# A change to a kernel

A Trainium2 kernel in raw Bass. Each change is traced through the code before it is run; then its result is given, and at the end why.

## The inputs

From the reference program:

~~~python
kernel_name = 'mk_flamingo_gated_d2_seqx_r8_eb2b2c'
~~~

The reference program's inputs, by name, type and shape:

~~~text
x: float32 [32, 128, 128]
ctx_1024: float32 [32, 77, 128]
mask_SxS2_bk1: bool [128, 77]
g_xattn: float32 [2]
g_ffn: float32 [2]
L0_xattn_w_q: float32 [128, 128]
L0_xattn_w_k: float32 [128, 128]
L0_xattn_w_v: float32 [128, 128]
L0_ffn_Wg: float32 [128, 8]
L0_ffn_W1: float32 [8, 128, 256]
L0_ffn_b1: float32 [8, 256]
L0_ffn_W2: float32 [8, 256, 128]
L0_ffn_b2: float32 [8, 128]
L1_xattn_wq: float32 [128, 128]
L1_xattn_bq: float32 [128]
L1_xattn_wk: float32 [128, 128]
L1_xattn_bk: float32 [128]
L1_xattn_wv: float32 [128, 128]
L1_xattn_bv: float32 [128]
L1_xattn_wo: float32 [128, 128]
L1_xattn_bo: float32 [128]
L1_ffn_W_gate_router: float32 [128, 8]
L1_ffn_expert_bias: float32 [8]
L1_ffn_Wg: float32 [8, 128, 96]
L1_ffn_Wu: float32 [8, 128, 96]
L1_ffn_Wd: float32 [8, 96, 128]
L1_ffn_Wg_s: float32 [128, 96]
L1_ffn_Wu_s: float32 [128, 96]
L1_ffn_Wd_s: float32 [96, 128]
~~~

## The kernel

This version passes the check below. Parts that the changes do not touch are left out, as marked.

~~~python
from contextlib import ExitStack
import concourse.bass as bass
from concourse import mybir
F32 = mybir.dt.float32
F32R = mybir.dt.float32r
BF16 = mybir.dt.bfloat16
F16 = mybir.dt.float16
U8 = mybir.dt.uint8
ALU = mybir.AluOpType
ACT = mybir.ActivationFunctionType
AX = mybir.AxisListType
P = 128
D = 128
NB = 32
TG = 4
NG = NB // TG
GT = TG * P
# ... lines 18 to 20 left out
E = 8
HC = 2
F1 = 96
FC = 7
# ... lines 25 to 35 left out
class Group:
    def __init__(self, i, c):
        self.i, self.c, self.parity = i, c, c % 2
    def at(self, n, k):
        return n * self.c + k if self.i is None else self.i * (2 * n) + (n * self.c + k)
    def pair(self, n, k):
        return n * (self.c // 2) + k if self.i is None else self.i * n + (n * (self.c // 2) + k)
    def tiles(self):
        return bass.ds(self.at(TG, 0), TG)
    def tile(self, t):
        return bass.ds(self.at(TG, t), 1)
    def cols(self, n):
        return bass.ds(self.at(n, 0), n)
def pipeline(eng, step, after_first=None):
    step(Group(None, 0), None, None)
    if after_first:
        after_first()
    step(Group(None, 1), Group(None, 0), None)
    with eng.Fori(0, (NG - 2) // 2) as i:
        step(Group(i, 2), Group(i, 1), Group(i, 0))
        step(Group(i, 3), Group(i, 2), Group(i, 1))
    step(None, Group(None, NG - 1), Group(None, NG - 2))
    step(None, None, Group(None, NG - 1))
class Link:
    def __init__(self, eng, sem, g, n):
        self.eng, self.sem, self.g, self.n, self.k = eng, sem, g, n, 0
    def __call__(self, ins, wait=None):
# ... lines 63 to 79 left out
def flamingo_kernel(nc, x, ctxT, mask, gates, ident_in, rank_in, weights, wq0, wk0, wv0T,
# ... lines 81 to 83 left out
    def sb(name, shape, dt=F32):
        return scope[0].enter_context(nc.sbuf_tensor(name, shape, dt))
# ... lines 86 to 89 left out
    def sem(name):
        return ctx.enter_context(nc.semaphore(name))
    with ctx:
        psum = ctx.enter_context(nc.psum_tensor("psum", [P, 8, 512], F32))
        bank = [psum[:, i, :] for i in range(8)]
# ... lines 95 to 98 left out
        sc_h = sb("sc_h", [P, NB, E], F32R)
        sc_l = sb("sc_l", [P, NB, E], F32R)
# ... lines 101 to 119 left out
        sel0 = wpart("sel0")[0].rearrange("p (e c) -> p e c", e=E)
# ... lines 121 to 142 left out
        lt_s = sb("lt_s", [P, 2, GT])
        ss = sb("ss", [P, 2, TG, P])
        st = sb("st", [P, 2, GT], F32R)
# ... lines 146 to 166 left out
        first = [
# ... lines 168 to 175 left out
        sp_parts, act_parts, dve_parts, pe_parts, pool_parts = [], [], [], [], []
# ... lines 177 to 185 left out
        class LayerNorm:
            def __init__(self, name, t_bank, bufs, to_split=True, dst=None):
# ... lines 188 to 193 left out
                self.lo_done = sem(f"{name}_low_done")
# ... lines 195 to 197 left out
            def dve_stats(self, v, g):
                st, m, _, _, _ = self.bufs
# ... lines 200 to 222 left out
            def pool_norm(self, q, g):
                _, m, _, rs, xo = self.bufs
                p = g.parity
                q.tensor_tensor(xo[:, p], x_all[:, g.tiles(), :],
                                m[:, p, :, 0:1].broadcast_to([P, TG, D]), ALU.subtract).then_inc(self.centred, 1)
                q.wait_ge(self.rstd_ready, g.at(1, 1))
                q.wait_ge(self.centred, g.at(1, 1))
                q.tensor_tensor(xo[:, p], xo[:, p], rs[:, p, :].unsqueeze(2).broadcast_to([P, TG, D]),
                                ALU.mult).then_inc(self.xn_ready, 1)
# ... lines 232 to 237 left out
            def act_high(self, a, g):
                a.wait_ge(self.t_ready, g.at(1, 1))
                if self.split:
                    o = xh[:, g.cols(1), :]
                    a.activation(o, self.bank.rearrange("p (a c) -> p a c", a=1), ACT.Copy).then_inc(self.hi_done, 1)
                else:
                    a.activation(self.dst[:, g.parity, :], self.bank, ACT.Copy).then_inc(self.hi_done, 1)
            def dve_low(self, v, g):
                v.wait_ge(self.hi_done, g.at(1, 1))
                v.tensor_tensor(xl[:, g.cols(1), :], self.bank.rearrange("p (a c) -> p a c", a=1),
                                xh[:, g.cols(1), :].bitcast(F32), ALU.subtract).then_inc(self.lo_done, 1)
        class RouterLogits:
# ... lines 250 to 255 left out
            def pe_product(self, pe, g):
                pe.wait_ge(self.ln.lo_done, g.at(1, 1))
# ... lines 258 to 262 left out
            def act_copy(self, a, g):
                a.wait_ge(self.lt_ready, g.at(1, 1))
                a.activation(lt_s[:, g.parity, :], self.lt_bank, ACT.Copy).then_inc(self.lt_copied, 1)
# ... lines 266 to 279 left out
        def sp_x(sp, g):
            xv = x.rearrange("b p d -> p b d")
            sp.dma_start(x_all[:, g * TG:(g + 1) * TG, :], xv[:, g * TG:(g + 1) * TG, :]).then_inc(s_x[g % 2], 16)
        def sp_setup(sp):
            for dst, src in first:
                sp.dma_start(dst, src).then_inc(s_first, 16)
            sp_x(sp, 0)
        sp_parts.append(sp_setup)
        def pool_setup(q):
            q.memset(half_neg[:], -0.5).then_inc(s_pool, 1)
            q.memset(ss[:], 0.0).then_inc(s_pool, 1)
# ... lines 291 to 295 left out
        def act_setup(a):
            a.wait_ge(s_first, 16 * len(first))
            a.activation(tg[:], gate_in[:], ACT.Tanh).then_inc(s_tanh, 1)
            a.wait_ge(s_m0, 1)
            a.activation(w_m0[:], bank[0][:, 0:P], ACT.Copy).then_inc(s_m0e, 1)
            a.wait_ge(s_dvec, 1)
        act_parts.append(act_setup)
        def pe_setup(pe):
            pe.wait_ge(s_first, 16 * len(first))
# ... lines 305 to 307 left out
        def dve_setup_late(v):
# ... lines 309 to 320 left out
            v.tensor_scalar(exp_scale[:], some_key[:], -float(DH) ** -0.5, float(DH) ** -0.5, ALU.mult,
                            ALU.add).then_inc(s_dve_setup, 1)
        def act_setup_late(a):
            a.wait_ge(s_m0, 2)
            a.activation(bo_all[:], bank[5][:, 0:P], ACT.Copy, scale=tg[:, 1:2]).then_inc(s_m0e, 1)
# ... lines 326 to 329 left out
        def act_split(a_, a):
            a_.wait_ge(s_dma[a.parity], a.pair(16, 16))
            a_.activation(w_hi[:, a.cols(WPIECE)], stage[:, a.parity, :], ACT.Copy).then_inc(s_split_hi, 1)
# ... lines 333 to 359 left out
        def sp_a(sp):
            for g in range(NG):
                if g >= 2:
                    sp.wait_ge(a_v_ready, g - 1)
                sp.dma_start(ctxg[:, g % 2, :], ctxT[:, g * GK:(g + 1) * GK]).then_inc(a_ctx[g % 2], 16)
                if g + 1 < NG:
                    if g >= 1:
                        sp.wait_ge(ln0.stats_ready, g)
                    sp_x(sp, g + 1)
                if g == 2:
                    for dst, src in small:
                        sp.dma_start(dst, src).then_inc(s_small, 16)
                if g >= 2:
                    sp.wait_ge(s_split, g - 1)
                sp.dma_start(stage[:, g % 2, :], weights[:, g * WPIECE:(g + 1) * WPIECE]).then_inc(s_dma[g % 2], 16)
        sp_parts.append(sp_a)
        def pool_a(q):
            def step(a, m, t):
                if t:
                    ln1.pool_rstd(q, t)
                if a:
                    ln0.pool_rstd(q, a)
                    pool_split(q, a)
            pipeline(q, step)
        pool_parts.append(pool_a)
        def pe_a(pe):
            def step(a, m, t):
# ... lines 387 to 396 left out
                if a:
                    p = a.parity
                    first = a.i is None and a.c == 0
                    pe.wait_ge(a_ctx[p], a.pair(16, 16))
# ... lines 401 to 440 left out
        def act_a(a_):
            def step(a, m, t):
                if a:
                    p = a.parity
                    a_.wait_ge(a_k_ready, a.at(1, 1))
                    a_.activation(A["k0"][:, p, :], bank[1][:, 0:GK], ACT.Copy).then_inc(a_k_done, 1)
                    a_.wait_ge(a_v_ready, a.at(1, 1))
                    a_.activation(A["v0"][:, p, :], bank[2][0:S2, :], ACT.Copy).then_inc(a_v_done, 1)
                if m:
                    p = m.parity
                    a_.wait_ge(a_sub, m.at(1, 1))
                    a_.activation(A["pr"][:, p, :, :], A["sm"][:, p, :, :], ACT.Exp,
                                  bias=zero_col[:, 0:1], scale=float(D) ** -0.5).then_inc(a_exp, 1)
                    a_.wait_ge(a_pt_ready, m.at(1, 1))
                    a_.activation(A["pt"][:, p, :], bank[4][0:S2, :], ACT.Copy).then_inc(a_pt_done, 1)
                if a:
                    act_split(a_, a)
                if t:
                    ln1.act_high(a_, t)
                if a:
                    ln0.act_high(a_, a)
                if t:
                    lg0.act_copy(a_, t)
                    if not m:
                        act_setup_late(a_)
                        Route(0, HEAD, rt_tail).act_ratio(a_)
            pipeline(a_, step)
        act_parts.append(act_a)
        def dve_a(v):
            route = Route(0, HEAD, route_buffers(stage[:].rearrange("p a c -> p (a c)")))
            def step(a, m, t):
# ... lines 472 to 481 left out
                if m:
# ... lines 483 to 487 left out
                    v.tensor_tensor(A["sm"][:, p, :, :], s,
                                    A["mx"][:, p, :].unsqueeze(2).broadcast_to([P, TG, S2]), ALU.subtract).then_inc(a_sub, 1)
                if a:
                    wait_apart(v, s_x[a.parity], a.pair(16, 16))
                    ln0.dve_stats(v, a)
                if t:
                    ln1.dve_norm(v, t)
                    if not m:
# ... lines 496 to 498 left out
                        route.first(v)
                if a:
                    if not (a.i is None and a.c < 2):
                        v.wait_ge(ln0.t_ready, a.at(1, -1))
                    ln0.dve_norm(v, a)
                if m:
# ... lines 505 to 507 left out
                    link(v.tensor_reduce(A["rs"][:, p, :], A["pr"][:, p, :, :], AX.X, ALU.add))
                    link(v.reciprocal(A["ri"][:, p, :], A["rs"][:, p, :]))
                    if m.i is None and m.c == 0:
                        v.wait_ge(s_tanh, 1)
                    v.tensor_scalar(A["rg"][:, p, :], A["ri"][:, p, :], tg[:, 0:1], None, ALU.mult).then_inc(a_rg, 1)
# ... lines 513 to 520 left out
            pipeline(v, step)
        dve_parts.append(dve_a)
# ... lines 523 to 527 left out
        class Route:
            links = exps = asks = rounds = 0
            def __init__(self, layer, tiles, rt):
                self.layer, self.tiles, self.rt = layer, tiles, rt
                self.n = tiles.stop - tiles.start
                self.r1 = {n: r1[n][:, tiles] for n in r1}
# ... lines 534 to 537 left out
            def bc(self, t):
                return t.unsqueeze(2).broadcast_to([P, self.n, E])
            def pick_part(self, v, k, values, best, onehot):
                rt, r1, link = self.rt, self.r1, self.link
                rankb = rank[:].unsqueeze(1).broadcast_to([P, self.n, E])
                if k == 0:
                    link(v, v.tensor_reduce(best, values, AX.X, ALU.max))
                    link(v, v.tensor_tensor(rt["pick"][:], values, self.bc(best), ALU.is_ge))
                if k == 1:
                    link(v, v.tensor_tensor(rt["tmp"][:], rt["pick"][:], rankb, ALU.mult))
                    link(v, v.tensor_reduce(r1["c"], rt["tmp"][:], AX.X, ALU.max))
                if k == 2:
                    link(v, v.tensor_tensor(onehot, rt["tmp"][:], self.bc(r1["c"]), ALU.is_equal))
# ... lines 551 to 553 left out
            def act_sigmoid(self, a):
                a.activation(self.rt["wt"][:], logits[:, self.tiles, :], ACT.Exp, bias=zero_col[:, 0:1],
# ... lines 556 to 560 left out
            def first(self, v):
                rt, r1, link = self.rt, self.r1, self.link
                if self.layer == 0:
                    self.values = logits[:, self.tiles, :]
                else:
                    Route.exps += 1
                    v.wait_ge(s_re, Route.exps)
                    link(v, v.tensor_scalar(rt["tmp"][:], rt["wt"][:], 1.0, None, ALU.add))
                    link(v, v.reciprocal(rt["sig"][:], rt["tmp"][:]))
                    link(v, v.tensor_tensor(rt["val"][:], rt["sig"][:],
                                            eb1[:].unsqueeze(1).broadcast_to([P, self.n, E]), ALU.add))
                    self.values = rt["val"][:]
                self.pick(v, self.values, r1["m"], rt["first"][:])
# ... lines 574 to 579 left out
            def mask_first(self, v):
                rt = self.rt
                self.link(v, v.scalar_tensor_tensor(out=rt["wt"][:], in0=rt["first"][:], scalar=TAKEN,
                                                    in1=self.values, op0=ALU.mult, op1=ALU.add))
# ... lines 584 to 586 left out
            def shares(self, v):
# ... lines 588 to 590 left out
                link(v, v.tensor_scalar(r1["m"], r1["e"], 1.0, None, ALU.add))
                link(v, v.reciprocal(r1["w1"], r1["m"]))
                link(v, v.tensor_tensor(r1["w2"], r1["e"], r1["w1"], ALU.mult))
# ... lines 594 to 597 left out
            def split(self, v):
                rt, r1, link, bc = self.rt, self.r1, self.link, self.bc
                if self.layer == 0:
                    v.tensor_tensor(rt["pick"][:], rt["first"][:], bc(r1["w1"]), ALU.mult)
                    link(v, v.tensor_tensor(rt["tmp"][:], rt["second"][:], bc(r1["w2"]), ALU.mult))
                    link(v, v.tensor_tensor(rt["wt"][:], rt["pick"][:], rt["tmp"][:], ALU.add))
                else:
                    link(v, v.tensor_tensor(rt["pick"][:], rt["first"][:], rt["second"][:], ALU.add))
                    link(v, v.tensor_tensor(rt["tmp"][:], rt["pick"][:], rt["sig"][:], ALU.mult))
                    link(v, v.tensor_reduce(r1["d"], rt["tmp"][:], AX.X, ALU.add))
                    link(v, v.tensor_scalar(r1["m"], r1["d"], EPS_ROUTE, None, ALU.add))
                    link(v, v.reciprocal(r1["w1"], r1["m"]))
                    link(v, v.tensor_tensor(rt["wt"][:], rt["tmp"][:], bc(r1["w1"]), ALU.mult))
                gate = tg[:, 2 + self.layer:3 + self.layer]
                link(v, v.tensor_scalar(rt["pick"][:], rt["wt"][:], gate, None, ALU.mult))
                link(v, v.tensor_copy(sc_h[:, self.tiles, :], rt["pick"][:]))
                Route.rounds += 1
                v.tensor_tensor(sc_l[:, self.tiles, :], rt["pick"][:], sc_h[:, self.tiles, :].bitcast(F32),
                                ALU.subtract).then_inc(s_route, 1)
                v.wait_ge(s_route, Route.rounds)
            def all(self, v):
                self.first(v)
# ... lines 620 to 628 stand in the diff
                self.ss_ready = sem(f"{name}_weights_placed")
                self.ss_chain = sem(f"{name}_weights_chain")
                self.st_ready = sem(f"{name}_weights_transposed")
                self.st_done = sem(f"{name}_weights_copied")
                self.z_ready = sem(f"{name}_hidden_ready")
                self.z_read = sem(f"{name}_hidden_read")
                self.bc_ready = sem(f"{name}_spread_ready")
                self.scaled = sem(f"{name}_hidden_scaled")
                self.hi_done = sem(f"{name}_hidden_high")
                self.lo_done = sem(f"{name}_hidden_low")
# ... lines 639 to 642 left out
            def first(self, g):
                return g.i is None and g.c == 0
            def before(self, eng, s, g, k, back):
                if g.i is None and self.n * g.c + k - back < 0:
                    return
                eng.wait_ge(s, g.at(self.n, k - back + 1))
            def prev(self, m, t, k, back=1):
                return (m, k - back) if k >= back else (t, self.n + k - back)
            def dve_place(self, v, a):
                p = a.parity
# ... lines 653 to 659 stand in the diff
                    ins = pe.transpose(misc[:, b * P:(b + 1) * P], ss[:, a.parity, b, :], ident[:])
# ... lines 661 to 666 stand in the diff
                self.before(a_, self.used, g, k, 2)
                q = (self.n * g.c + k) % 2
                a_.activation(*self.high(q), ACT.Copy).then_inc(self.hi_done, 1)
            def dve_low(self, v, g, k):
                self.before(v, self.hi_done, g, k, 0)
                q = (self.n * g.c + k) % 2
                o, i0, i1 = self.low(q)
                v.tensor_tensor(o, i0, i1, ALU.subtract).then_inc(self.lo_done, 1)
            def act_y(self, a_, t, ybank):
                a_.wait_ge(self.used, t.at(self.n, self.n))
                a_.activation(self.y[:, t.parity, :], ybank, ACT.Copy).then_inc(self.y_done, 1)
            def pe_y(self, pe, t, misc):
                pe.wait_ge(self.y_done, t.at(1, 1))
                for b in range(TG):
                    ins = pe.transpose(misc[:, b * P:(b + 1) * P], self.y[:, t.parity, b * P:(b + 1) * P], ident[:])
                ins.then_inc(self.yt_ready, 1)
            def dve_residual(self, v, t, misc):
                v.wait_ge(self.yt_ready, t.at(1, 1))
                xt = x_all[:, t.tiles(), :]
                v.tensor_tensor(xt, misc.rearrange("p (b c) -> p b c", b=TG), xt, ALU.add).then_inc(self.res, 1)
# ... lines 687 to 692 stand in the diff
        ln2 = LayerNorm("b_ln", MISC, (stats, mv, vpe, rstd, xn))
# ... lines 694 to 699 stand in the diff
            def hidden_of(g, e):
                q = e % 2
                h, l = xh[:, g.cols(1), :], xl[:, g.cols(1), :]
                xb.before(pe, xb.z_read, g, e, 2)
                for c in range(HC):
                    o = Z[q][c].rearrange("p (a c) -> p a c", a=1)
                    ins = product3(pe, o, w1s(w1h, e, c), w1s(w1l, e, c), h, l)
                ins.then_inc(xb.z_ready, 1)
            def up(g, e):
                q = e % 2
                if not (xb.first(g) and e < 2):
# ... lines 711 to 718 stand in the diff
                    if not xb.first(g):
                        pe.wait_ge(xb.y_done, g.at(1, 0))
                    pe.matmul(Y, b2h, st[:, g.parity, :], start=True, stop=False)
                    pe.matmul(Y, b2l, st[:, g.parity, :], start=False, stop=False)
                xb.before(pe, xb.lo_done, g, e, 0)
                for c in range(HC):
                    ins = product3(pe, Y, w1s(w2h, e, c), w1s(w2l, e, c), Bb["hh"][:, q, c, :], Bb["hl"][:, q, c, :],
                                   start=False, stop=(e == E - 1 and c == HC - 1))
# ... lines 727 to 729 left out
            def y_back(a, m, t):
                if a:
                    pe.wait_ge(xb.st_done, a.at(1, 1))
                elif m:
                    c_prepare["read"](pe)
                else:
                    pe.wait_ge(ln2.lo_done, t.at(1, 0))
                xb.pe_y(pe, t, MISC)
            def step(a, m, t):
                for e in range(E if m else LAG):
                    if m:
                        up(m, e)
                    if m and e == (4 if a else 5) and t:
                        y_back(a, m, t)
                    g, k = xb.prev(m, t, e, LAG)
                    if g:
                        down(g, k)
                    if m and not a and e in (0, 2):
                        c_prepare["pe"](pe, e // 2)
                    if m and e == 2 and a:
                        place(a)
                    if m and e == 7 and t:
                        ln2.pe_transpose(pe, t)
                if not m:
                    if a:
                        pe.wait_ge(ln0.hi_done, NG)
                        pe.wait_ge(a_k_done, NG)
                        pe.wait_ge(a_v_done, NG)
                        pe.wait_ge(a_sub, NG)
                        hidden_of(a, 0)
                        hidden_of(a, 1)
                        place(a)
                    if t:
                        y_back(a, m, t)
                        c_prepare["pe"](pe, 2)
                        ln2.pe_transpose(pe, t)
            pipeline(pe, step)
        pe_parts.append(pe_b)
        def act_b(a_):
            tail = Route(0, TAIL, rt_tail)
# ... lines 770 to 776 stand in the diff
            def step(a, m, t):
                if m:
                    for e in range(E):
                        if e == LAG and t:
                            xb.act_y(a_, t, Y)
                        relu(m, e)
                        g, k = xb.prev(m, t, e)
                        if g:
                            xb.act_high(a_, g, k)
                        if xb.first(m) and e == 6:
                            tail.act_ratio(a_)
                        if not a and e in (1, 3):
                            c_prepare["act"](a_, e // 2)
                        if e == 3 and a:
                            xb.act_place(a_, a, MISC)
                        if e == 7 and t:
                            ln2.act_high(a_, t)
                else:
                    if a:
                        xb.act_place(a_, a, MISC)
                    if t:
                        xb.act_high(a_, t, E - 1)
                        xb.act_y(a_, t, Y)
                        ln2.act_high(a_, t)
                        c_prepare["act"](a_, 2)
            pipeline(a_, step)
        act_parts.append(act_b)
        def dve_b(v):
            tail = Route(0, TAIL, rt_tail)
            def route_last(e):
# ... lines 807 to 809 left out
                first = tail.values, tail.r1["m"], rt_tail["first"][:]
                second = rt_tail["wt"][:], tail.r1["m2"], rt_tail["second"][:]
                if e < 3:
                    tail.pick_part(v, e, *first)
# ... lines 814 to 816 left out
                    tail.pick_part(v, e - 3, *second)
                if e == 5:
                    tail.difference(v)
                if e == 6:
                    tail.shares(v)
                if e == 7:
                    tail.split(v)
            v.wait_ge(s_pool, 2)
# ... lines 825 to 834 stand in the diff
            def step(a, m, t):
                if m:
                    for e in range(E):
                        scale(m, e)
                        g, k = xb.prev(m, t, e)
                        if g:
                            low(g, k)
                        if e == 0 and a:
                            xb.dve_place(v, a)
                        if xb.first(m):
                            route_last(e)
                        if not a and e in (1, 3):
                            c_prepare["dve"](v, e // 2)
                        if e == (4 if a else 5) and t:
                            xb.dve_residual(v, t, MISC)
                            ln2.dve_stats(v, t)
                        if e == (5 if a else 6) and t:
                            ln2.dve_norm(v, t)
                        if e == 7 and t:
                            ln2.dve_low(v, t)
                else:
                    if a:
                        xb.dve_place(v, a)
                    if t:
                        low(t, E - 1)
                        xb.dve_residual(v, t, MISC)
                        ln2.dve_stats(v, t)
                        ln2.dve_norm(v, t)
                        ln2.dve_low(v, t)
            pipeline(v, step)
        dve_parts.append(dve_b)
        def pool_b(q):
            def step(a, m, t):
                if t:
                    ln2.pool_rstd(q, t)
            pipeline(q, step, lambda: c_prepare["pool"](q))
        pool_parts.append(pool_b)
# ... lines 872 to 877 left out
        s0, s1_ = WCOL["sel0"][0], WCOL["sel1"][0]
        q_later = w_hi[:, s0:s0 + 2 * GT].rearrange("p (a t) -> p a t", a=2)
        q_first = w_lo[:, s0:s0 + 2 * GT].rearrange("p (a t) -> p a t", a=2)
        khl = w_lo[:, s1_:s1_ + 2 * GK].rearrange("p (a t) -> p a t", a=2)
        qs = w_hi[:, w1_0:w1_0 + 2 * NC4 * GT].rearrange("p (a c t) -> p a c t", a=2, c=NC4)
        q_dram = nc.dram_tensor("c_q_spread", [2, P, 2, GT], F32).ap()
        k_dram = nc.dram_tensor("c_k_spread", [2, P, 2, GK], F32).ap()
# ... lines 885 to 889 left out
        ot = sb("c_ot", [P, GT])
# ... lines 891 to 910 left out
        def qhl(a):
            return q_first if a.i is None and a.c == 0 else q_later
# ... lines 913 to 915 left out
        def prep_bank(a, u):
            return (bank[7], bank[7], bank[0])[u] if a.i is None and a.c == 0 else bank[5]
        ln3 = LayerNorm("c_ln", M1, (stats, mv, vpe, rstd, xn))
        lg1 = RouterLogits("c_router", ln3, wg1h, wg1l, M1, M1)
        def before(eng, s, n, g, k, back=0, wait=None):
            if g.i is None and n * g.c + k - back < 0:
                return
            if wait:
                wait(eng, s, g.at(n, k - back + 1))
            else:
                eng.wait_ge(s, g.at(n, k - back + 1))
        def lagged(m, t, k):
# ... lines 928 to 939 stand in the diff
                sp.dma_start(k_dram[p], khl.bitcast(F32)).then_inc(k_spread[p], 16)
            def place_keys(a):
                p = a.parity
                if a.i is None and a.c < 2:
                    sp.wait_ge(kb_zero, a.c + 1)
                sp.wait_ge(k_spread[p], a.pair(16, 16))
                for s, part in enumerate((0, 1, 0)):
                    for j in range(HQ):
                        r = 32 * s + DH * j
                        src = k_dram[p, :, part, :].rearrange("(c j d) k -> j d c k", c=NC4, j=HQ)[j]
                        sp.dma_start(kb[p][r:r + DH, :, j, :, :].rearrange("d c b k -> d c (b k)").bitcast(F32), src).then_inc(qk_in[p], 16)
            def spread_queries(a):
                p = a.parity
                before(sp, u_read, NU, a, 1)
                sp.dma_start(q_dram[p], qhl(a).bitcast(F32)).then_inc(q_spread[p], 16)
            def place_queries(a):
                p = a.parity
                sp.wait_ge(q_spread[p], a.pair(16, 16))
                if a.i is None and a.c == 0:
                    sp.wait_ge(xb.used, NG * E)
                for s, part in enumerate((0, 0, 1)):
# ... lines 961 to 968 stand in the diff
                    place_queries(a)
            pipeline(sp, step)
        sp_parts.append(sp_c)
        def pe_c(pe, early_only=False):
            def prepare(a, u):
                o = prep_bank(a, u)
                if u == 0:
                    before(pe, v_copied, 1, a, 0, 1)
                    pe.wait_ge(c_ctx[a.parity], a.pair(16, 16))
                    ins = pe.matmul(o[:, 0:GK], wk1[:], ctxg[:, a.parity, :], start=True, stop=True)
                else:
                    if o is bank[5]:
# ... lines 981 to 984 left out
            def prepare_values(a):
                before(pe, u_read, NU, a, 0 if a.i is None and a.c == 0 else 1)
# ... lines 987 to 990 left out
            def scores(m, h):
                b = h // 2
                before(pe, s1_sub, NHALF, m, h, 1)
                if h == 0:
                    pe.wait_ge(qk_in[m.parity], m.pair(240, 240))
                    if m.i is None and m.c == 0:
                        pe.wait_ge(v_copied, 1)
                for k in range(2):
                    c = (h % 2) * 2 + k
                    o = bank[k][:, 0:GK]
                    pe.matmul(o, ident_bf[:], mask_bf[:].unsqueeze(1).broadcast_to([P, HQ, SK]), start=True, stop=False)
# ... lines 1002 to 1012 left out
            def values(g, k):
                b = k // 2
                before(pe, pt_done, NQ, g, 2 * k + 1)
                if k % 2 == 0:
                    before(pe, o_read, TG, g, b, 1)
                    if b == 0:
                        pe.wait_ge(v_copied, g.at(1, 1))
                        if g.i is None and g.c == 0:
# ... lines 1021 to 1043 left out
            def early(*units):
                for u in units:
                    if u == 0:
                        pe.wait_ge(ln2.lo_done, NG - 2)
# ... lines 1048 to 1051 left out
                    if u < NU:
                        prepare(Group(None, 0), u)
                    else:
                        prepare_values(Group(None, 0))
            if early_only:
                return early
            def step(a, m, t):
                for i in range(NQ):
                    g, q = lagged(m, t, i - 10)
                    if g and q % NC4 == 0:
                        out_back(g, q // NC4)
                    g, q = lagged(m, t, i - 5)
                    if g and q % 2 == 1:
                        values(g, q // 2)
                    if t and i == 8:
                        turn_out(t)
                    g, q = lagged(m, t, i - 3)
                    if g:
                        transpose(g, q)
                    if m and i % 2 == 1 and i < NQ - 1:
                        scores(m, (i + 1) // 2)
                    if a and i == NQ - 1:
                        scores(a, 0)
                    if a and m and i in (0, 3):
                        prepare(a, i // 3)
                    if a and m and i == 6:
                        prepare_values(a)
                    if t and i == 9:
                        project(t)
                    if t and i == 13:
                        ln3.pe_transpose(pe, t)
                    if t and i == 14:
                        lg1.pe_product(pe, t)
                    if t and i == 15:
                        lg1.pe_transpose(pe, t)
            pe.wait_ge(ln2.lo_done, NG)
            pipeline(pe, step)
        pe_parts.append(pe_c)
        def act_c(a_, early_only=False):
            def prepare(a, u):
                w = (GK, GT)[u]
# ... lines 1093 to 1095 left out
            def prepare_values(a):
                before(a_, v_ready, 1, a, 0)
                before(a_, pv_used, NHALF, a, NHALF - 1, 2 * NHALF)
                if a.i is None and a.c == 0:
# ... lines 1100 to 1104 left out
            def copy(g, q):
                before(a_, t1_ready, NQ, g, q)
                before(a_, pv_used, NHALF, g, q // 2, 2)
                a_.activation(pt[:, q % NC4, :], bank[2 + q % 2][0:S2, :], ACT.Copy).then_inc(pt_done, 1)
# ... lines 1109 to 1119 left out
            if early_only:
                return early
            def step(a, m, t):
                if t and not m:
                    a_.wait_ge(lg1.lg_copied, NG - 1)
                    Route(1, HEAD, route_buffers_c()).act_sigmoid(a_)
                for i in range(NQ):
                    if m and i % 2 == 1:
                        exp(m, i // 2)
                    if t and i == 8:
                        a_.wait_ge(ot_ready, t.at(1, 1))
                        a_.activation(ot[:], M1, ACT.Copy).then_inc(ot_done, 1)
                    g, q = lagged(m, t, i - 3)
                    if g:
                        copy(g, q)
                    if a and m and i in (1, 4):
                        prepare(a, i // 3)
                    if a and m and i == 7:
                        prepare_values(a)
                    if t and i == 13:
                        ln3.act_high(a_, t)
                    if t and i == 15:
                        lg1.act_copy(a_, t)
            pipeline(a_, step)
        act_parts.append(act_c)
        def dve_c(v, early_only=False):
            route = Route(1, HEAD, route_buffers_c())
            def prepare(a, u):
                w = (GK, GT)[u]
                hl = (khl, qhl(a))[u]
                before(v, u_act, NU, a, u)
                v.scalar_tensor_tensor(out=hl[:, 1, :], in0=prep_bank(a, u)[:, 0:w], scalar=(bk1, bq1)[u][:, 0:1],
                                       in1=hl[:, 0, :].bitcast(F32), op0=ALU.add, op1=ALU.subtract).then_inc(u_read, 1)
# ... lines 1153 to 1159 left out
            def shift(m, h):
# ... lines 1161 to 1163 left out
                v.tensor_tensor(sm1[:, h % 2, :, :].rearrange("p (k j) s -> p k j s", k=2), s,
                                mm.unsqueeze(3).broadcast_to([P, 2, HQ, S2]), ALU.subtract).then_inc(s1_sub, 1)
# ... lines 1166 to 1177 left out
            def divide(g, b):
                before(v, o_inv, TG, g, b)
                o = on[:, b, :].rearrange("p (c r j d) -> p c r j d", c=2, r=2, j=HQ)
                for r in range(2):
                    ins = v.tensor_tensor(o[:, :, r], back()[:, :, :, r, 0:DH],
                                          oi[:, r].unsqueeze(3).broadcast_to([P, 2, HQ, DH]), ALU.mult)
                ins.then_inc(o_done, 1)
            def residual(t):
                wait_apart(v, c_bias, t.at(1, 1))
                v.wait_ge(wo_ready, t.at(1, 1))
                xt = x_all[:, t.tiles(), :].rearrange("p b d -> p (b d)")
                v.scalar_tensor_tensor(out=xt, in0=M1, scalar=tg[:, 1:2], in1=xt,
                                       op0=ALU.mult, op1=ALU.add).then_inc(c_res, 1)
                wait_apart(v, c_res, t.at(1, 1))
            def early(*units):
                for u in units:
                    prepare(Group(None, 0), u)
            if early_only:
                return early
            def step(a, m, t):
                for i in range(NQ):
# ... lines 1199 to 1212 left out
                    if t and not m and i == 8:
                        route.first(v)
# ... lines 1215 to 1226 left out
            pipeline(v, step)
        dve_parts.append(dve_c)
        def pool_c(q_):
# ... lines 1230 to 1236 left out
            q_.wait_ge(ln2.lo_done, NG)
# ... lines 1238 to 1240 left out
            def add_bias(t):
                xt = x_all[:, t.tiles(), :]
                q_.tensor_tensor(xt, xt, bo_all[:].unsqueeze(1).broadcast_to([P, TG, D]), ALU.add).then_inc(c_bias, 1)
            def step(a, m, t):
                if t:
                    add_bias(t)
                    ln3.pool_rstd(q_, t)
                    ln3.pool_norm(q_, t)
            pipeline(q_, step)
        pool_parts.append(pool_c)
        def pool_clear(q_):
# ... lines 1252 to 1257 stand in the diff
        c_prepare["dve"] = lambda v, *units: dve_c(v, early_only=True)(*units)
        new_scope()
        B = dict(hr=sb("d_hr", [P, 2, HC, GT]), hs=sb("d_hs", [P, 2, 1, GT]),
                 hh=sb("d_hh", [P, 2, 1, GT], F32R), hl=sb("d_hl", [P, 2, 1, GT], F32R),
                 y=sb("d_y", [P, 2, GT]))
        xd = ExpertPass("d", FC, B["y"])
        sg = B["hr"]
        d_silu, d_mul = sem("d_silu_done"), sem("d_product_done")
        xd.high = lambda q: (B["hh"][:, q, 0, :], B["hs"][:, q, 0, :])
        xd.low = lambda q: (B["hl"][:, q, 0, :], B["hs"][:, q, 0, :], B["hh"][:, q, 0, :].bitcast(F32))
        def gus(w, k, c):
            return w[:, (k * FC + c) * P:(k * FC + c + 1) * P]
        def pe_d(pe):
            pe.wait_ge(ln3.lo_done, NG)
            def up(g, e):
# ... lines 1273 to 1281 left out
                xd.before(pe, xd.scaled, g, e, 2)
                pe.matmul(SBC[q], sel1[:, e, :], st[:, g.parity, :], start=True, stop=True).then_inc(xd.bc_ready, 1)
            def down(g, e):
                q = (FC * g.c + e) % 2
                if e == 0 and not xd.first(g):
                    pe.wait_ge(xd.y_done, g.at(1, 0))
                xd.before(pe, xd.lo_done, g, e, 0)
                product3(pe, Y, wdh[:, e * P:(e + 1) * P], wdl[:, e * P:(e + 1) * P], B["hh"][:, q, 0, :],
                         B["hl"][:, q, 0, :], start=(e == 0), stop=(e == FC - 1)).then_inc(xd.used, 1)
            def place(a):
                xd.pe_place(pe, a, MISC)
            def y_back(a, t):
                if a:
                    pe.wait_ge(xd.st_done, a.at(1, 1))
                elif not xd.first(t):
                    pe.wait_ge(xd.res, t.at(1, 0))
                xd.pe_y(pe, t, MISC)
            def step(a, m, t):
                for e in range(FC if m else LAG):
                    if m:
                        up(m, e)
                    g, k = xd.prev(m, t, e, LAG)
                    if g:
                        down(g, k)
                    if m and e == 2 and a:
                        place(a)
                    if m and e == 5 and t:
                        y_back(a, t)
                if not m:
                    if a:
                        place(a)
                    if t:
                        y_back(a, t)
            pipeline(pe, step)
        pe_parts.append(pe_d)
        def act_d(a_):
# ... lines 1318 to 1326 left out
            def step(a, m, t):
                if m:
                    for e in range(FC):
                        if e == LAG and t:
                            xd.act_y(a_, t, Y)
                        silu(m, e)
                        g, k = xd.prev(m, t, e)
                        if g:
                            xd.act_high(a_, g, k)
                        if e == 3 and a:
                            xd.act_place(a_, a, MISC)
                else:
                    if t:
                        xd.act_high(a_, t, FC - 1)
                        xd.act_y(a_, t, Y)
                    if a:
                        xd.act_place(a_, a, MISC)
            pipeline(a_, step, route_last)
        act_parts.append(act_d)
        def dve_d(v):
# ... lines 1347 to 1351 left out
            v.tensor_copy(ss[:, :, :, E:E + 1].rearrange("p a b c -> p (a b) c"),
                          sg_gate_h[:].bitcast(F32).unsqueeze(1).broadcast_to([P, 2 * TG, 1]))
            v.tensor_copy(ss[:, :, :, 32 + E:33 + E].rearrange("p a b c -> p (a b) c"),
                          sg_gate_l[:].bitcast(F32).unsqueeze(1).broadcast_to([P, 2 * TG, 1]))
            def mul(g, e):
                q = (FC * g.c + e) % 2
                xd.before(v, d_silu, g, e, 0)
                v.tensor_tensor(sg[:, q, 1, :], sg[:, q, 0, :], Z[q][1], ALU.mult).then_inc(d_mul, 1)
            def scale(g, e):
                q = (FC * g.c + e) % 2
                xd.before(v, d_mul, g, e, 0)
                xd.before(v, xd.bc_ready, g, e, 0)
                xd.before(v, xd.lo_done, g, e, 2)
                v.tensor_tensor(B["hs"][:, q, 0, :], sg[:, q, 1, :], SBC[q], ALU.mult).then_inc(xd.scaled, 1)
# ... lines 1366 to 1368 left out
            def step(a, m, t):
                if m:
                    for e in range(FC):
                        mul(m, e)
                        g, k = xd.prev(m, t, e)
                        if g:
                            low(g, k)
                        scale(m, e)
                        if e == 0 and a:
                            xd.dve_place(v, a)
                        if xd.first(m) and e in (1, 3, 5):
                            (tail.first, tail.second, tail.weights)[e // 2](v)
                        if e == 6 and t:
                            xd.dve_residual(v, t, MISC)
                else:
                    if a:
                        xd.dve_place(v, a)
                    if t:
                        low(t, FC - 1)
                        xd.dve_residual(v, t, MISC)
            pipeline(v, step)
        dve_parts.append(dve_d)
        def sp_d(sp):
            ov = out.rearrange("b p d -> p b d")
            with sp.Fori(0, NG // 2) as i:
                for c in range(2):
                    g = Group(i, c)
                    sp.wait_ge(xd.res, g.at(1, 1))
                    sp.dma_start(ov[:, g.tiles(), :], x_all[:, g.tiles(), :]).then_inc(s_out[c], 16)
            for c in range(2):
                sp.wait_ge(s_out[c], 16 * (NG // 2))
# ... lines 1400 to 1422 left out
def kernel(**inputs):
# ... lines 1424 to 1457 left out
    sel0, sel1 = z(P, E, P), z(P, FC, P)
# ... lines 1459 to 1485 left out
~~~

## The check

Each version is built for the chip and then run in the instruction-level simulator with its race detector on. The run must end, and the outputs must be finite and agree with the reference within bounds. A version can fail by a data race, a semaphore race, a deadlock, NaN or inf, wrong values, a read of memory that it has not written, or a refusal by the build. The simulator fills memory that was never written with NaN and refuses most reads of bytes that still belong to an earlier tile.

## Change 1, to the kernel above

~~~diff
--- before.py
+++ after.py
@@ -620,9 +620,11 @@
                 self.second(v)
                 self.weights(v)
         new_scope()
-        B = dict(hr=sb("b_hr", [P, 2, HC, GT]), hs=sb("b_hs", [P, 2, HC, GT]),
+        SLOTS = 4
+        b_hr = sb("b_hr", [P, 2, HC, GT])
+        B = dict(hr=b_hr, hs=b_hr,
                  hh=sb("b_hh", [P, 2, HC, GT], F32R), hl=sb("b_hl", [P, 2, HC, GT], F32R),
-                 y=sb("b_y", [P, 2, GT]))
+                 y=sb("b_y", [P, 2, GT]), bc=sb("b_bc", [P, SLOTS, GT]))
         class ExpertPass:
             def __init__(self, name, n, y):
                 self.n, self.y = n, y
@@ -653,7 +655,9 @@
                 if not (a.i is None and a.c < 2):
                     v.wait_ge(self.st_ready, a.at(1, -1))
                 v.tensor_copy(ss[:, p, :, 0:E], sc_h[:, a.tiles(), :].bitcast(F32))
-                v.tensor_copy(ss[:, p, :, 32:32 + E], sc_l[:, a.tiles(), :].bitcast(F32)).then_inc(self.ss_ready, 1)
+                v.tensor_copy(ss[:, p, :, 32:32 + E], sc_l[:, a.tiles(), :].bitcast(F32))
+                v.tensor_tensor(ss[:, p, :, 64:64 + E], sc_h[:, a.tiles(), :].bitcast(F32),
+                                sc_l[:, a.tiles(), :].bitcast(F32), ALU.add).then_inc(self.ss_ready, 1)
             def pe_place(self, pe, a, misc):
                 pe.wait_ge(self.ss_ready, a.at(1, 1))
                 for b in range(TG):
@@ -661,6 +665,8 @@
                 ins.then_inc(self.st_ready, 1)
             def act_place(self, a_, a, misc):
                 a_.wait_ge(self.st_ready, a.at(1, 1))
+                if self is xb and not self.first(a):
+                    a_.activation(lt_s[64:64 + E, a.parity, :], misc[64:64 + E], ACT.Copy).then_inc(self.rows_done, 1)
                 a_.activation(st[:, a.parity, :], misc, ACT.Copy).then_inc(self.st_done, 1)
             def act_high(self, a_, g, k):
                 self.before(a_, self.scaled, g, k, 0)
@@ -687,6 +693,9 @@
                 wait_apart(v, self.res, t.at(1, 1))
         Z, SBC, Y, MISC = [bank[0:2], bank[2:4]], [bank[4], bank[5]], bank[6], bank[7]
         xb = ExpertPass("b", E, B["y"])
+        xb.rows_done, xb.rows_out = sem("b_rows_copied"), [sem("b_rows_stored0"), sem("b_rows_stored1")]
+        xb.spread_in = [sem(f"b_spread_loaded{i}") for i in range(SLOTS)]
+        xb.rows_dram = nc.dram_tensor("b_rows", [2, E, GT], F32).ap()
         Bb = B
         xb.high = lambda q: (Bb["hh"][:, q, :, :], Bb["hs"][:, q, :, :])
         xb.low = lambda q: (Bb["hl"][:, q, :, :], Bb["hs"][:, q, :, :], Bb["hh"][:, q, :, :].bitcast(F32))
@@ -694,6 +703,25 @@
         def w1s(w, e, c):
             return w[:, (e * HC + c) * P:(e * HC + c + 1) * P]
         c_prepare = {}
+        def sp_b(sp):
+            c_prepare["sp"](sp)
+            def step(a, m, t):
+                if not a or xb.first(a):
+                    return
+                p = a.parity
+                sp.wait_ge(xb.rows_done, a.at(1, 0))
+                sp.dma_start(xb.rows_dram[p, 0:4, :], lt_s[64:68, p, :]).then_inc(xb.rows_out[p], 16)
+                xb.before(sp, xb.scaled, a, 0, SLOTS)
+                sp.dma_start(xb.rows_dram[p, 4:E, :], lt_s[68:64 + E, p, :]).then_inc(xb.rows_out[p], 16)
+                for e in range(E):
+                    if e == 0:
+                        sp.wait_ge(xb.rows_out[p], a.pair(32, 32 * p))
+                    else:
+                        xb.before(sp, xb.scaled, a, e, SLOTS)
+                    sp.dma_start(Bb["bc"][:, e % SLOTS, :],
+                                 xb.rows_dram[p, e:e + 1, :].broadcast_to([P, GT])).then_inc(xb.spread_in[e % SLOTS], 16)
+            pipeline(sp, step)
+        sp_parts.append(sp_b)
         def pe_b(pe):
             pe.wait_ge(s_split, NG)
             pe.wait_ge(ln1.lo_done, NG)
@@ -711,8 +739,9 @@
                     hidden_of(g, e)
                 if e == 0:
                     pe.wait_ge(xb.st_done, g.at(1, 1))
-                xb.before(pe, xb.scaled, g, e, 2)
-                pe.matmul(SBC[q], sel0[:, e, :], st[:, g.parity, :], start=True, stop=True).then_inc(xb.bc_ready, 1)
+                if xb.first(g):
+                    xb.before(pe, xb.scaled, g, e, 2)
+                    pe.matmul(SBC[q], sel0[:, e, :], st[:, g.parity, :], start=True, stop=True).then_inc(xb.bc_ready, 1)
             def down(g, e):
                 q = e % 2
                 if e == 0:
@@ -770,7 +799,7 @@
             def relu(g, e):
                 q = e % 2
                 xb.before(a_, xb.z_ready, g, e, 0)
-                xb.before(a_, xb.scaled, g, e, 2)
+                xb.before(a_, xb.lo_done, g, e, 2)
                 for c in range(HC):
                     ins = a_.activation(Bb["hr"][:, q, c, :], Z[q][c], ACT.Relu, bias=b1s[:, e, c:c + 1])
                 ins.then_inc(xb.z_read, 1)
@@ -825,10 +854,14 @@
             def scale(g, e):
                 q = e % 2
                 xb.before(v, xb.z_read, g, e, 0)
-                xb.before(v, xb.bc_ready, g, e, 0)
-                xb.before(v, xb.lo_done, g, e, 2)
+                if xb.first(g):
+                    xb.before(v, xb.bc_ready, g, e, 0)
+                    spread = SBC[q]
+                else:
+                    v.wait_ge(xb.spread_in[e % SLOTS], g.at(32, 16 * (e // SLOTS + 1) - 32))
+                    spread = Bb["bc"][:, e % SLOTS, :]
                 v.tensor_tensor(Bb["hs"][:, q, :, :], Bb["hr"][:, q, :, :],
-                                SBC[q].unsqueeze(1).broadcast_to([P, HC, GT]), ALU.mult).then_inc(xb.scaled, 1)
+                                spread.unsqueeze(1).broadcast_to([P, HC, GT]), ALU.mult).then_inc(xb.scaled, 1)
             def low(g, k):
                 xb.before(v, xb.used, g, k, 2)
                 xb.dve_low(v, g, k)
@@ -928,12 +961,15 @@
             return (m, k) if k >= 0 else (t, NQ + k)
         def route_buffers_c():
             return route_buffers(sm1[:].rearrange("p a h k -> p (a h k)"), ctxg[:].rearrange("p a k -> p (a k)"))
-        def sp_c(sp):
+        def sp_c(sp, early_only=False):
             def load_context(a):
                 if a.i is None and a.c < 2:
                     sp.wait_ge(a_v_ready, NG)
                 before(sp, v_ready, 1, a, 0, 2)
                 sp.dma_start(ctxg[:, a.parity, :], ctxT[:, a.cols(GK)]).then_inc(c_ctx[a.parity], 16)
+            if early_only:
+                load_context(Group(None, 0))
+                return
             def spread_keys(a):
                 p = a.parity
                 before(sp, u_read, NU, a, 0)
@@ -961,8 +997,9 @@
                     src = q_dram[p, :, part, :].rearrange("(c r) t -> r c t", c=NC4)
                     sp.dma_start(qs[32 * s:32 * s + 32, p, :, :].bitcast(F32), src).then_inc(qk_in[p], 16)
             def step(a, m, t):
+                if a and not (a.i is None and a.c == 0):
+                    load_context(a)
                 if a:
-                    load_context(a)
                     spread_keys(a)
                     place_keys(a)
                     spread_queries(a)
@@ -1252,6 +1289,7 @@
             q_.wait_ge(xb.scaled, E - 2)
             q_.memset(kb[0].bitcast(F32), 0.0).then_inc(kb_zero, 1)
         c_prepare["pool"] = pool_clear
+        c_prepare["sp"] = lambda sp: sp_c(sp, early_only=True)
         c_prepare["read"] = lambda pe: pe.wait_ge(u_read, 2)
         c_prepare["pe"] = lambda pe, *units: pe_c(pe, early_only=True)(*units)
         c_prepare["act"] = lambda a, *units: act_c(a, early_only=True)(*units)
~~~

### Trace

1. The hunks in order.
 - B drops `b_hs` (hs becomes `b_hr`) and gains `b_bc` [P,4,512].
 - `dve_place` adds columns 64:72 of ss, the sum of sc_h and sc_l.
 - `act_place` copies `misc[64:72]` into `lt_s[64:72, parity]` and increments rows_done.
 - Seven semaphores and the DRAM tensor `b_rows` [2,8,512] are added.
 - `sp_b` stores the rows and loads four broadcast slots.
 - `up` issues the SBC matmul, with its scaled wait, only for group 0.
 - `relu` waits on lo_done instead of scaled.
 - `scale` reads bc for groups 1 to 7 and loses its lo_done wait.
 - `sp_c` splits off the first `load_context`, and c_prepare gets "sp".

2. Space. Old B holds hr 8192 + hs 8192 + hh 8192 + hl 8192 + y 4096 = 36864 bytes. New B holds 8192 × 3 + 4096 + bc 8192 = 36864. The growth is zero, and later allocations keep their base.
 The inner layout does move: hh sits where hs was and bc takes the last 8 KiB. Could a new occupant hit a phase-a access? hh is written after scaled(0,0), which follows z_read, z_ready and PE's position in phase b. The first bc DMA follows rows_done, behind ACT, PE and DVE. Those three engines are past phase a by then.

3. In-place hidden. Relu(e) writes hr[q], and the readers of the old contents are scale(e-2), act_high(e-2) and dve_low(e-2). `xb.before(a_, xb.lo_done, g, e, 2)` waits for 8g+e-1 increments, which is low(e-2) complete. That low waited hi_done(e-2), so all three readers are behind it. Scale(e) waits z_read(e) and inherits the removed lo_done wait.

4. Does that new wait close a cycle? At e=1 of group m, ACT waits lo_done(t,7). DVE issues low(t,7) at m's e=0, after scale(m,0), and it needs hi_done(t,7), which ACT issued at its e=0, before relu(m,1). It also needs used(t,5). The value of LAG is left out, but the PE order behind that wait was needed before and needs nothing from relu(m,1).
 In group 0, `tail.act_ratio` at e=6 comes after relu(6), which needs lo_done(4). DVE issues low(4) at e=5, before route_last(5). Relu(7) needs low(5), issued at e=6 before route_last(6). No cycle.

5. The removed scaled wait on PE guarded SBC reuse, and SBC is now written only for g=0, where the wait stays. Z is guarded by z_read in `hidden_of`, hh/hl by lo_done and used, and Y by y_done. MISC for place(a) is guarded by ss_ready(a), which DVE raises after the previous `ln2.dve_low`. The `st_done` wait at e=0 was kept.

6. Row counts. rows_done rises once for each of groups 1..7, so group a brings it to a, and `a.at(1, 0)` gives 1 for group 1, 2 for Group(0,2) and 7 for Group(2,3).
 rows_out: group 1 waits pair(32,32) = 0+32 = 32. Group 2 waits 0+32+0 = 32 on the other semaphore. Group 3 waits 32+32 = 64. Group 7 waits 64+32+32 = 128, after four rounds of 32. The two stores share one semaphore, but the full sum is awaited, so no partial sum can pass.

7. Spread counts. Each slot's semaphore gains 32 per group. Group 1 e=0 waits 32+16-32 = 16; e=4 waits 32. Group 2 e=0 waits 48, e=4 waits 64. Group 7 e=7 waits 224, its last value.
 Can two loads on one slot be in flight together? Load e=4 waits for scaled 8a+1, meaning scale(a,0), which itself waited for load e=0. Load (a,0) waits scaled 8a-3, which is scale(a-1,4), the last user of slot 0. Each increment is separated from the next by a wait.

8. SP liveness. For a=1, SP waits rows_done 1 (ACT at m=0, e=3), then scaled 5, then the stores, then scaled 6, 7, 8. Load e=4 needs scaled 9, which needs only load e=0. Load e=7 needs 12. For a=2, rows_done 2 comes from ACT at m=1, e=3, fed by PE at e=2 and DVE at e=0. Group 7's last load needs scaled 60, within phase b. No cycle appears.

9. Reuse of lt_s and b_rows. ACT's next write to lt_s parity p, for a+2, follows st_ready(a+2), ss_ready(a+2) and scale(a+1,0), so all of group a's spread loads have been waited for, and these followed both stores. The DRAM rows are rewritten after the same chain. That matters because the Trainium skill's DMA page says a shared queue does not order dependent DMAs; here every store-to-load pair has SP's wait on 32.
 The first write of lt_s in phase b follows PE's place, behind the phase-a transposes on PE. The phase-c `lg1.act_copy` comes after the last scale. Where rt_tail lives is left out, so overlap with lt_s cannot be excluded from print.

10. Values. The transpose puts column 64+e of ss at row 64+e of MISC; `lt_s[64:68]` fills rows 0:4 and `lt_s[68:72]` fills 4:8. Row e in token order equals what the selector matmul produced. Group 7's scores come from TAIL, split at e=7 of group 0, long before its place.
 A side effect: st rows 64:72 are no longer zero, also in phase d, and they enter matmuls with sel0, sel1, b2h and b2l. Those come from `z(P, E, P)`-style zero arrays whose fill lines are left out. The score layout uses rows 0:8 and 32:40, plus E and 32+E in phase d, so zero rows at 64:72 are likely but not shown.

11. Operands. ACT reads PSUM partitions 64:72 and writes SBUF at 64, in fp32; start 64 is a quadrant boundary. The DVE sum and the scale have both SBUF inputs starting at partition 0, so the two-input quadrant hang noted for VectorE does not arise. The broadcast source is DRAM with a repeated row, and the Trainium skill's DMA page allows a source to repeat. Each destination element is named once. ss columns 64:72 are overwritten only after st_ready(a-2)'s transposes.

12. Early context load. PE's early unit 0 in the m=7 step needs c_ctx[0] at 16. SP would now reach sp_c only after all of sp_b, but `c_prepare["sp"](sp)` loads group 0 first, behind a_v_ready = 8. Its `before` returns at once, since 0-2 < 0. The later step skips exactly Group(None,0), so c_ctx counts are unchanged. The key and query placement of group 0 moves later, and phase b's `u_read` wait does not depend on SP's placement.
 Pool's kb[0] clear after scaled 6 has the same predecessors as before.

13. Weighing. No certain fault is found. The residual risks are the unseen selector and bias rows at 64:72 (F), an unseen alias of lt_s (B), and the semaphore total (H). The riskiest new access is the DMA into `Bb["bc"][:, e % SLOTS, :]`, closed by `xb.before(sp, xb.scaled, a, e, SLOTS)` together with DVE's spread_in wait. The forecast is that the version passes.

Verdict before the run: it passes the check (chance of passing: 84 in 100).

### Result

The version passed the check. It also gave the right result on a Trainium2 chip.

## Why change 1 passed

A near version failed with a data race:

~~~text
PsumBankConflict: PSUM bank conflict (core 0): PE WRITE(psum) and the earlier Activation READ(psum) both use PSUM bank 7, partitions 64-95, and nothing orders them: the earlier instruction is Activation instruction #110 and engine PE is only synchronized with Activation instructions through #109.
Prior Instruction I-829 : ACT Activation out=[dt.float32@lt_s_set+65536:[[1024, 8], [1, 512]]] in=[dt.float32@psum_set+265728:[[4096, 8], [1, 512]], 0, 1, 0] func=ActivationFunctionType.Copy  update:S[b_rows_copied]++1
[cut]
~~~

From that version to this one:

~~~diff
--- before.py
+++ after.py
@@ -666,7 +666,7 @@
             def act_place(self, a_, a, misc):
                 a_.wait_ge(self.st_ready, a.at(1, 1))
-                a_.activation(st[:, a.parity, :], misc, ACT.Copy).then_inc(self.st_done, 1)
                 if self is xb and not self.first(a):
                     a_.activation(lt_s[64:64 + E, a.parity, :], misc[64:64 + E], ACT.Copy).then_inc(self.rows_done, 1)
+                a_.activation(st[:, a.parity, :], misc, ACT.Copy).then_inc(self.st_done, 1)
             def act_high(self, a_, g, k):
                 self.before(a_, self.scaled, g, k, 0)
@@ -705,4 +705,5 @@
         c_prepare = {}
         def sp_b(sp):
+            c_prepare["sp"](sp)
             def step(a, m, t):
                 if not a or xb.first(a):
@@ -961,5 +962,5 @@
         def route_buffers_c():
             return route_buffers(sm1[:].rearrange("p a h k -> p (a h k)"), ctxg[:].rearrange("p a k -> p (a k)"))
-        def sp_c(sp):
+        def sp_c(sp, early_only=False):
             def load_context(a):
                 if a.i is None and a.c < 2:
@@ -967,4 +968,7 @@
                 before(sp, v_ready, 1, a, 0, 2)
                 sp.dma_start(ctxg[:, a.parity, :], ctxT[:, a.cols(GK)]).then_inc(c_ctx[a.parity], 16)
+            if early_only:
+                load_context(Group(None, 0))
+                return
             def spread_keys(a):
                 p = a.parity
@@ -994,6 +998,7 @@
                     sp.dma_start(qs[32 * s:32 * s + 32, p, :, :].bitcast(F32), src).then_inc(qk_in[p], 16)
             def step(a, m, t):
+                if a and not (a.i is None and a.c == 0):
+                    load_context(a)
                 if a:
-                    load_context(a)
                     spread_keys(a)
                     place_keys(a)
@@ -1285,4 +1290,5 @@
             q_.memset(kb[0].bitcast(F32), 0.0).then_inc(kb_zero, 1)
         c_prepare["pool"] = pool_clear
+        c_prepare["sp"] = lambda sp: sp_c(sp, early_only=True)
         c_prepare["read"] = lambda pe: pe.wait_ge(u_read, 2)
         c_prepare["pe"] = lambda pe, *units: pe_c(pe, early_only=True)(*units)
~~~

The easiest place to break is the second reader of `MISC` (PSUM bank 7) that `act_place` gains. PE writes that bank again in `y_back`: with `a` present it does `pe.wait_ge(xb.st_done, a.at(1, 1))`, then `xb.pe_y(pe, t, MISC)` transposes into it. PE never waits on `rows_done`; only SP does. `st_done` must therefore stand for both ACT reads.

It does, because the copy into `lt_s[64:64 + E, a.parity, :]` is issued before the copy into `st`, which carries `.then_inc(self.st_done, 1)`. The skill's TensorE page calls ACT's queue strict FIFO, and the message counts synchronization by ACT instruction number, so the wait on the later copy covers the earlier one.

The near version had the two copies in the other order. Its message names the `b_rows_copied` copy as ACT #110, with PE "only synchronized with Activation instructions through #109", in bank 7, partitions 64-95. That fits the `st` copy being #109. The PE write is likely a `pe_y` transpose, since the message does not print it. The skill's PSUM page makes a PE write and an ACT read in one bank and quadrant at the same time a hardware collision on the chip; no chip run of the near version is shown.

The trace in hindsight. No step decides the place that could break. Step 5 covers the PE write in `place(a)` and says `st_done` was kept, but no step asks whether the new `misc[64:64 + E]` read is ordered before `pe_y` writes the bank. Step 13 picks the `Bb["bc"]` load as riskiest instead.

Step 8 is false in "then scaled 5, then the stores": for a=1 the first store, rows 0:4, follows rows_done alone; only the second waits for scaled 5. The liveness conclusion stands.

Steps 9, 10 and 13 left doubts on unseen lines: an alias of `lt_s`, selector and bias rows at 64:72, and the semaphore total. The pass shows none of them breaks the check. Step 10's claim about `TAIL` also rested on a left-out value, and step 4 left `LAG` open.

To carry over. When a second read of a PSUM bank by the same engine is added beside one whose semaphore releases the bank to PE, check that an increment PE waits on, directly or through another engine's wait, sits on the last of the reads in that engine's issue order or on a later compute instruction or drain of it.
